# A change to a kernel

A Trainium2 kernel in raw Bass. Each change is traced through the code before it is run; then its result is given, and at the end why.

## The inputs

The reference program's inputs, by name, type and shape:

~~~text
L0_attn_x: float32 [8, 256, 128]
L0_attn_Wq: float32 [128, 1024]
L0_attn_Wk: float32 [128, 1024]
L0_attn_Wv: float32 [128, 256]
L0_attn_Wo: float32 [256, 128]
L0_attn_Wg: float32 [128, 8]
L0_attn_bg: float32 [8]
L0_attn_Wog: float32 [128, 256]
L0_ffn_weight: float32 [128, 128]
L0_ffn_bias: float32 [128]
L1_attn_q_w: float32 [128, 128]
L1_attn_q_b: float32 [128]
L1_attn_k_w: float32 [128, 128]
L1_attn_k_b: float32 [128]
L1_attn_v_w: float32 [128, 128]
L1_attn_v_b: float32 [128]
L1_attn_o_w: float32 [128, 128]
L1_attn_o_b: float32 [128]
L1_ffn_router_w: float32 [128, 16]
L1_ffn_wg_r: float32 [16, 128, 32]
L1_ffn_wu_r: float32 [16, 128, 32]
L1_ffn_wd_r: float32 [16, 32, 128]
L1_ffn_wg_s: float32 [2, 128, 64]
L1_ffn_wu_s: float32 [2, 128, 64]
L1_ffn_wd_s: float32 [2, 64, 128]
~~~

## The kernel

This version passes the check below. Parts that the changes do not touch are left out, as marked.

~~~python
from contextlib import ExitStack
import concourse.bass as bass
from concourse import mybir
ALU = mybir.AluOpType
ACT = mybir.ActivationFunctionType
AX = mybir.AxisListType
F32 = mybir.dt.float32
BF16 = mybir.dt.bfloat16
U32 = mybir.dt.uint32
RMAX = bass.bass_isa.ReduceOp.max
P = 128
B, S, D = 8, 256, 128
C = S // P
H, DV = 8, 32
GATE_NORM = 16.0
G2 = H * DV // P
HPB = P // DV
NH, HD = 16, 8
QG = 4
NE, ME = 16, 32
NBLK = 5
EPB = P // ME
EPS = 1e-5
FLT_MAX = 3.4028234663852886e38
FP8_MAX = 448.0
STEPS = 4
# ... lines 27 to 29 left out
    def spikes(cur):
        mem, n = np.float32(0.0), 0
        for _ in range(STEPS):
            reset = thr if mem > thr else np.float32(0.0)
            mem = np.float32(np.float32(np.float32(beta * mem) + cur) - reset)
            n += int(mem > thr)
        return n
# ... lines 37 to 47 left out
def wait_apart(eng, semaphore, value, met):
    value = value if isinstance(value, int) else eng.to_reg(value)
    eng.wait_ge(*met)
    eng.wait_ge(semaphore, value)
class Chain:
    def __init__(self, eng, sem, index, per):
        self.eng, self.sem, self.index, self.per, self.k = eng, sem, index, per, 0
    def link(self, ins):
        self.k += 1
        ins.then_inc(self.sem, 1)
    def meet(self):
        self.eng.wait_ge(self.sem, self.index * self.per + self.k)
    def __call__(self, ins, met=None):
        self.link(ins)
        value = self.index * self.per + self.k
        if met is None:
            self.eng.wait_ge(self.sem, value)
        else:
            wait_apart(self.eng, self.sem, value, met)
    def end(self):
        assert self.k == self.per, f"{self.k} links, {self.per} counted on"
def fused_layers(nc, a, out):
    x_dram = a["x"].rearrange("b (c p) d -> b p c d", p=P)
    out_dram = out.rearrange("b (c p) d -> b p c d", p=P)
    with ExitStack() as ctx:
        def sb(name, shape, dt=F32):
            return ctx.enter_context(nc.sbuf_tensor(name, shape, dt))
        def sem(name):
            return ctx.enter_context(nc.semaphore(name))
        wqT = sb("wqT", [P, H, P]); wkT = sb("wkT", [P, H, P])
        wvg = sb("wvg", [P, H * DV + H]); wog = sb("wog", [P, H * DV]); wo = sb("wo", [P, G2, D])
        rows = sb("rows", [P, H + 3 * D])
        cols = sb("cols", [P, 2])
        cst = sb("cst", [P, 3 * P + 4 + NE + H + (NBLK - 1) * P])
        ffw = sb("ffw", [P, D])
        wqkvo = sb("wqkvo", [P, 4, D])
        wr = sb("wr", [P, NE]); wup = sb("wup", [P, NBLK, 2, P]); wdn = sb("wdn", [P, NBLK, D])
        bg_r, fb_r = rows[:, 0:H], rows[:, H:H + D]
        vb_r, ob_r = rows[:, H + D:H + 2 * D], rows[:, H + 2 * D:H + 3 * D]
        ident, later, upto = cst[:, 0:P], cst[:, P:2 * P], cst[:, 2 * P:3 * P]
        gmask = cst[:, 3 * P:3 * P + 4]
        rev = cst[:, 3 * P + 4:3 * P + 4 + NE]
        head_of = cst[:, 3 * P + 4 + NE:3 * P + 4 + NE + H]
        esel = cst[0:3 * NE, 3 * P + 4 + NE + H:]
        identb = sb("identb", [P, P], BF16)
        shut = sb("shut", [P, P], BF16)
        eselb = sb("eselb", [3 * NE, (NBLK - 1) * P], BF16)
        amat = sb("amat", [P, H, P])
        wfT = sb("wfT", [P, D], BF16)
        half = sb("half", [P, 2])
        xa = sb("xa", [P, B * C, D])
        la = sb("la", [P, B * C, H])
        lz = sb("lz", [P, 4, B * C, H])
        cum = sb("cum", [P, 2, B * C, H])
        lp = sb("lp", [P, B * C, P], BF16)
        lpT = sb("lpT", [P, B * C, P], BF16); lnT = sb("lnT", [P, B * C, P], BF16)
        oneh = sb("oneh", [P, H, P], BF16)
        amax = sb("amax", [P, B])
        sw = sb("sw", [P, 4]); sx = sb("sx", [P, 4]); scl = sb("scl", [P, 1])
        wq_t = sb("wq_t", [P, 2, D])
        q8 = sb("q8", [P, B * C, D], BF16)
        xs = sb("xs", [P, 2, C, D]); xT = sb("xT", [P, 2, S])
        xTa = sb("xTa", [P, B, S])
        gT = sb("gT", [P, 2, H, S]); vs = sb("vs", [P, 2, C, H * DV])
        dd = sb("dd", [P, C, H, P]); pp = sb("pp", [P, C, H, P])
        laB = sb("laB", [P, H * DV]); wv = sb("wv", [P, H]); vw = sb("vw", [P, H * DV])
        el = sb("el", [P, G2, P]); ogt = sb("ogt", [P, G2, S]); st = sb("st", [P, H * DV])
        t0 = sb("t0", [P, G2, P]); t1 = sb("t1", [P, G2, P]); oT = sb("oT", [P, G2, S])
        rs = sb("rs", [P, C, D]); bn = sb("bn", [P, C, 6]); mv = sb("mv", [P, C, 2]); rstd = sb("rstd", [P, 2, C])
        qy = sb("qy", [P, C, D]); q8T = sb("q8T", [P, S], BF16)
        fb = sb("fb", [P, C, D], BF16)
        x2T = sb("x2T", [P, S]); cur = sb("cur", [P, 3, S])
# ... lines 120 to 128 left out
        x3T = sb("x3T", [P, 2, S]); cr = sb("cr", [P, C, D])
        lg = sb("lg", [P, 5, C, NE]); ls = sb("ls", [P, 4, C]); m8 = sb("m8", [P, C, 8]); two8 = sb("two8", [P, C, 8])
        comb = sb("comb", [P, C, NE])
        comb3 = sb("comb3", [P, C, 3, NE], BF16); crest = sb("crest", [P, C, NE])
        cT = sb("cT", [3 * NE, S], BF16); cB = sb("cB", [P, NBLK - 1, S])
        th = sb("th", [P, 2, S]); ha = sb("ha", [P, 2, S]); hb = sb("hb", [P, NBLK, S]); hc = sb("hc", [P, NBLK, S])
        yo = sb("yo", [P, 2, C, D])
        bank = [ctx.enter_context(nc.psum_tensor(f"bank{i}", [P, 512], F32)) for i in range(8)]
        two = [bank[0], bank[2]]
        wqk_in = sem("wqk_in"); w_in = sem("w_in"); w2_in = sem("w2_in"); c_in = sem("c_in"); cst_in = sem("cst_in")
        x0_in = [sem("x0_in_first"), sem("x0_in_second")]; x0T_ps = sem("x0T_ps"); x0T_sb = sem("x0T_sb"); z_ps = sem("z_ps"); z_sb = sem("z_sb")
        am_ps = sem("am_ps"); am_sb = sem("am_sb"); gate = sem("gate"); la_sb = sem("la_sb"); setup = sem("setup")
        half_sb = sem("half_sb")
        wmax = sem("wmax"); wmax_all = sem("wmax_all"); wf_sb = sem("wf_sb")
        xmax = sem("xmax"); xmax_all = sem("xmax_all"); dve_one = sem("dve_one"); act_one = sem("act_one")
        x_in = [sem("x_in_even"), sem("x_in_odd")]
        v_ps = sem("v_ps"); g_ps = sem("g_ps"); ax_ps = sem("ax_ps"); we_ps = sem("we_ps")
        og_ps = sem("og_ps"); s_ps = sem("s_ps"); st_ps = sem("st_ps"); o_ps = sem("o_ps"); y_ps = sem("y_ps")
        xT_sb = sem("xT_sb"); g_sb = sem("g_sb"); d_sb = sem("d_sb"); we_sb = sem("we_sb"); og_sb = sem("og_sb")
        st_sb = sem("st_sb"); v_sb = sem("v_sb"); p_sb = sem("p_sb"); oT_sb = sem("oT_sb"); r1_sb = sem("r1_sb")
        laB_sb = sem("laB_sb"); cum_ps = sem("cum_ps"); lp_sb = sem("lp_sb"); lp_ps = sem("lp_ps"); lpT_sb = sem("lpT_sb"); lpT2_sb = sem("lpT2_sb"); vw_sb = sem("vw_sb")
        mv_sb = sem("mv_sb"); rstd_sb = sem("rstd_sb"); c_oT = sem("c_oT"); c_ln = sem("c_ln"); c_pow = sem("c_pow")
        q8_sb = sem("q8_sb"); q8T_ps = sem("q8T_ps"); q8T_sb = sem("q8T_sb"); f_ps = sem("f_ps"); f_rd = sem("f_rd")
        x2_sb = sem("x2_sb"); x2T_ps = sem("x2T_ps"); x2T_sb = sem("x2T_sb"); qk_ps = sem("qk_ps"); qk_sb = sem("qk_sb")
        vv_ps = sem("vv_ps"); vv_sb = sem("vv_sb"); qk_n = sem("qk_n"); km_sb = sem("km_sb"); va_sb = sem("va_sb"); xo_sb = sem("xo_sb")
        sc_ps = sem("sc_ps"); e_sb = sem("e_sb"); pv_ps = sem("pv_ps"); tr_sb = sem("tr_sb"); aT_sb = sem("aT_sb")
        w_ps = sem("w_ps"); w_rd = sem("w_rd"); x3_sb = sem("x3_sb"); x3T_ps = sem("x3T_ps"); x3T_sb = sem("x3T_sb")
        lg_ps = sem("lg_ps"); lg_rd = sem("lg_rd"); lge = sem("lge"); cmb_sb = sem("cmb_sb"); cT_ps = sem("cT_ps")
        cT_sb = sem("cT_sb"); cB_ps = sem("cB_ps"); cB_sb = sem("cB_sb"); up_ps = sem("up_ps"); th_sb = sem("th_sb")
        hb_sb = sem("hb_sb"); hc_sb = sem("hc_sb"); dn_ps = sem("dn_ps"); dn_rd = sem("dn_rd"); yo_sb = sem("yo_sb")
        out_done = sem("out_done"); yo_free = sem("yo_free")
        amv_sb = sem("amv_sb"); ars_sb = sem("ars_sb"); cmv_sb = sem("cmv_sb"); crs_sb = sem("crs_sb")
        dmv_sb = sem("dmv_sb"); drs_sb = sem("drs_sb")
        k_q = sem("k_q"); k_a = sem("k_a"); k_lif = sem("k_lif"); k_n = sem("k_n"); k_c = sem("k_c")
        k_top = sem("k_top"); k_up = sem("k_up"); k_d = sem("k_d")
        c3_sb = sem("c3_sb"); k_c3 = sem("k_c3"); k_pa = sem("k_pa"); k_pc = sem("k_pc"); k_pd = sem("k_pd"); k_fin = sem("k_fin")
        def xg(k):
            return gT[:, 0].rearrange("p h t -> p (h t)")[:, k * B * C * D // 2:(k + 1) * B * C * D // 2].rearrange("p (n d) -> p n d", d=D)
        block = ctx.enter_context(nc.Block())
        def batches(eng, body):
            body(0, 0, False, False)
            body(1, 1, True, False)
            with eng.Fori(1, B // 2) as m:
                body(m * 2, 0, True, True)
                body(m * 2 + 1, 1, True, True)
        def steps(eng, body):
            body(-1, 1)
            body(0, 0)
            body(1, 1)
            with eng.Fori(1, B // 2 - 1) as m:
                body(m * 2, 0)
                body(m * 2 + 1, 1)
            for i in range(B - 2, B + 2):
                body(i, i % 2)
        def loads(b, par):
            return b * 8 - 8 * par + 16
        def alone(i):
            return isinstance(i, int) and i >= B
        def up_bank(i, k):
            return (7, 0, 1, 2, 3)[k] if alone(i) else (7, 6, 7, 7, 6)[k]
        def parts(i):
            if isinstance(i, int):
                return tuple(0 <= n < B for n in (i + 1, i, i - 1, i - 2))
            return True, True, True, True
        @block.sync
        def _(sp):
            sp.dma_start(cst[:], a["cst"]).then_inc(cst_in, 16)
            for k in range(2):
                sp.dma_start(xg(k), x_dram[k * B // 2:(k + 1) * B // 2].rearrange("b p c d -> p (b c) d")).then_inc(x0_in[k], 16)
# ... lines 198 to 202 left out
            def load(b, par, p1, p2):
                if p2:
                    sp.wait_ge(r1_sb, b - 1)
                sp.dma_start(xs[:, par], x_dram[bass.ds(b, 1)].rearrange("a p c d -> p (a c) d")).then_inc(x_in[par], 16)
            batches(sp, load)
            def store(b, par, p1, p2):
                sp.wait_ge(yo_sb, b + 1)
                sp.dma_start(out_dram[bass.ds(b, 1)].rearrange("a p c d -> p (a c) d"), yo[:, par]).then_inc(out_done, 16)
                sp.wait_ge(out_done, b * 16 + 16)
                sp.sem_inc(yo_free, 1)
# ... lines 213 to 215 left out
        def _(pe):
            pe.wait_ge(cst_in, 16)
            def x_transposes(k):
                pe.wait_ge(x0_in[k // (B // 4)], 16)
                for c in range(2 * C):
                    ins = nc.tensor.transpose(bank[k][:, c * P:(c + 1) * P],
                                              xg(k // (B // 4))[:, k % (B // 4) * 2 * C + c, :], ident)
                ins.then_inc(x0T_ps, 1)
# ... lines 224 to 240 left out
            def running_sums():
                pe.wait_ge(la_sb, 1)
                nc.tensor.matmul(bank[7][:, 0:B * C * H], upto, la[:].rearrange("p n h -> p (n h)"), start=True, stop=True)\
                    .then_inc(cum_ps, 1)
            def sums_by_row():
                pe.wait_ge(setup, 1)
                pe.wait_ge(lp_sb, 1)
                for k in range(2):
                    bt = bank[k][:, :].bitcast(BF16)
                    for n in range(B):
                        ins = nc.tensor.transpose(bt[:, n * P:(n + 1) * P], lp[:, k * B + n, :], identb[:])
                    ins.then_inc(lp_ps, 1)
                pe.wait_ge(lpT_sb, 1)
                pe.wait_ge(lpT2_sb, 1)
            def inside(b, par):
                pe.wait_ge(p_sb, b * 2 + 2)
                for c in range(C):
                    for g in range(G2):
                        for j in range(HPB):
                            h = g * HPB + j
                            ins = nc.tensor.matmul(bank[6][DV * j:DV * (j + 1), (c * G2 + g) * P:(c * G2 + g + 1) * P],
                                                   vs[:, par, c, h * DV:(h + 1) * DV], pp[:, c, h, :], start=True, stop=True)
            def across(b, par):
                pe.wait_ge(st_sb, b + 1)
                for g in range(G2):
                    for j in range(HPB):
                        h = g * HPB + j
                        ins = nc.tensor.matmul(bank[7][DV * j:DV * (j + 1), g * P:(g + 1) * P],
                                               st[:, h * DV:(h + 1) * DV], gT[:, par, h, P:S], start=True, stop=True)
                ins.then_inc(o_ps, 1)
            def out_proj(b):
                pe.wait_ge(oT_sb, b + 1)
                for c in range(C):
                    for g in range(G2):
                        ins = nc.tensor.matmul(bank[7][:, (2 + c) * P:(3 + c) * P], oT[:, g, c * P:(c + 1) * P], wo[:, g, :],
                                               start=(g == 0), stop=(g == G2 - 1))
                ins.then_inc(y_ps, 1)
            def attn(b, par, p1, p2):
                pe.wait_ge(xT_sb, b + 1)
                if p1:
                    pe.wait_ge(g_sb, b * 4)
# ... lines 282 to 291 left out
                for r in range(4):
                    if not p1 and r == 2:
                        running_sums()
                    if r == 1:
                        pe.wait_ge(v_sb, b + 1)
                    if r >= 2:
                        pe.wait_ge(g_sb, b * 4 + r - 1)
                    for k in range(2):
                        ins = nc.tensor.matmul(bank[5 - r % 2][:, k * S:(k + 1) * S], amat[:, 2 * r + k, :], xT[:, par, :],
                                               start=True, stop=True)
                    ins.then_inc(g_ps, 1)
                def decay(c):
                    if p1 or c:
                        pe.wait_ge(d_sb, b * 2 + c)
                    chunk = bass.ds(b * 2 + c, 1)
                    for h in range(H):
                        pair = bank[2 + h // 4][:, h % 4 * P:(h % 4 + 1) * P]
                        nc.tensor.matmul(pair, identb[:], shut[:], start=True, stop=False)
                        nc.tensor.matmul(pair, lnT[:, chunk, :].rearrange("p a s -> p (a s)"), oneh[:, h, :],
                                         start=False, stop=False)
                        ins = nc.tensor.matmul(pair, oneh[:, h, :], lpT[:, chunk, :].rearrange("p a t -> p (a t)"),
                                               start=False, stop=True)
                    ins.then_inc(ax_ps, 1)
                def scores(c):
                    if p1 or c:
                        pe.wait_ge(p_sb, b * 2 + c)
                    for k in range(2):
                        ins = nc.tensor.matmul(bank[k][:, :], xT[:, par, c * P:(c + 1) * P],
                                               gT[:, par, 4 * k:4 * k + 4, c * P:(c + 1) * P], start=True, stop=True)
                    ins.then_inc(s_ps, 1)
                if p1:
                    pe.wait_ge(oT_sb, b)
                for g in range(G2):
                    ins = nc.tensor.matmul(bank[6][:, g * S:(g + 1) * S], wog[:, g * P:(g + 1) * P], xT[:, par, :],
                                           start=True, stop=True)
                ins.then_inc(og_ps, 1)
                if not p1:
# ... lines 329 to 336 left out
                nc.tensor.matmul(bank[7][:, 256:256 + H], later, la[:, bass.ds(b * 2, 1), :].rearrange("p a h -> p (a h)"),
                                 start=True, stop=True)
                pe.wait_ge(laB_sb, b + 1)
                for g in range(G2):
                    ins = nc.tensor.matmul(bank[7][:, g * P:(g + 1) * P], laB[:, g * P:(g + 1) * P], upto,
# ... lines 342 to 344 left out
                scores(1)
                pe.wait_ge(vw_sb, b + 1)
                pe.wait_ge(x_in[par], loads(b, par))
                pe.wait_ge(we_sb, b + 1)
                nc.tensor.matmul(bank[7][:, 0:H * DV], xs[:, par, 0, :], vw[:], start=True, stop=True).then_inc(st_ps, 1)
            batches(pe, attn)
            pe.wait_ge(og_sb, B)
# ... lines 352 to 357 left out
            def score_half(i, par, g, half_):
                for q in (2 * half_, 2 * half_ + 1):
                    for c in range(C):
                        ins = nc.tensor.matmul(bank[q][:, c * S:(c + 1) * S],
                                               km[32 * q:32 * q + 32, par, g, c * P:(c + 1) * P],
                                               qn[32 * q:32 * q + 32, par, :], start=True, stop=True)
                ins.then_inc(sc_ps, 1)
            def score(i, par, g):
                if g == 0:
                    pe.wait_ge(km_sb, i + 1)
                for half_ in range(2):
                    n = i * 8 + 2 * g + half_ - 1
                    if not (isinstance(n, int) and n < 1):
                        pe.wait_ge(e_sb, n)
                    score_half(i, par, g, half_)
# ... lines 373 to 386 left out
            def step(i, par):
                ahead, core, behind, experts = parts(i)
                aa, cc, mm = i + 1, i - 1, i - 2
                def up(k):
                    bk = up_bank(i, k)
                    for n in range(2):
                        ins = nc.tensor.matmul(bank[bk][:, n * S:(n + 1) * S], wup[:, k, n, :], x3T[:, par, :], start=True, stop=True)
                    ins.then_inc(up_ps, 1)
                def spread(k):
                    for n in range(2):
                        ins = nc.tensor.matmul(bank[6][:, n * S:(n + 1) * S], eselb[:, (2 * k + n) * P:(2 * k + n + 1) * P],
                                               cT[:], start=True, stop=True)
                    ins.then_inc(cB_ps, 1)
# ... lines 400 to 430 left out
                if experts:
                    if up_bank(i, 2) == up_bank(i, 0):
                        pe.wait_ge(hb_sb, mm * NBLK + 1)
                    up(2)
                    if alone(i):
# ... lines 436 to 475 left out
                if experts:
                    pe.wait_ge(cB_sb, mm * 2 + 1)
                    spread(1)
                    if not alone(i):
                        pe.wait_ge(hb_sb, mm * NBLK + 3)
                        up(3)
                if ahead:
# ... lines 483 to 506 left out
                if experts:
                    pe.wait_ge(hb_sb, mm * NBLK + 5)
                    pe.wait_ge(cB_sb, mm * 2 + 2)
                    for c in range(C):
                        for k in range(NBLK):
                            if c == 0 and k:
                                pe.wait_ge(hc_sb, mm * (NBLK - 1) + k)
                            src = hc if k else hb
                            ins = nc.tensor.matmul(bank[6][:, c * P:(c + 1) * P], src[:, k, c * P:(c + 1) * P], wdn[:, k, :],
# ... lines 516 to 519 left out
        def _(act):
# ... lines 521 to 524 left out
            def take_xTa(k):
                act.wait_ge(x0T_ps, k + 1)
                nc.scalar.activation(xTa[:, 2 * k:2 * k + 2, :], bank[k][:, :].rearrange("p (b t) -> p b t", b=2), ACT.Copy)\
                    .then_inc(x0T_sb, 1)
            for k in range(B // 4):
                take_xTa(k)
            act.wait_ge(am_ps, 1)
            for k in range(2):
                ins = nc.scalar.activation(amat[:, 4 * k:4 * k + 4, :], bank[5 + k][:, :].rearrange("p (h d) -> p h d", h=4),
                                           ACT.Copy, scale=float(P) ** -0.5)
            ins.then_inc(am_sb, 1)
            for k in range(B // 4, B // 2):
                take_xTa(k)
            act.wait_ge(z_sb, 1)
            nc.scalar.activation(lz[:, 1], lz[:, 0], ACT.Abs, scale=1.0 / GATE_NORM).then_inc(act_one, 1)
            nc.scalar.activation(lz[:, 3], lz[:, 0], ACT.Relu, scale=-1.0 / GATE_NORM)
            act.wait_ge(act_one, 1)
            nc.scalar.activation(lz[:, 2], lz[:, 1], ACT.Exp, scale=-1.0).then_inc(act_one, 1)
            act.wait_ge(act_one, 2)
            nc.scalar.activation(lz[:, 1], lz[:, 2], ACT.Ln, bias=1.0).then_inc(gate, 1)
            def sums_by_row():
                act.wait_ge(lp_ps, 1)
                bt = bank[0][:, :].bitcast(BF16).rearrange("p (n t) -> p n t", n=B)
                nc.scalar.activation(lpT[:, 0:B, :], bt, ACT.Copy)
                nc.scalar.activation(lnT[:, 0:B, :], bt, ACT.Copy, scale=-1.0).then_inc(lpT_sb, 1)
            def attn(b, par, p1, p2):
                act.wait_ge(v_ps, b + 1)
                if p2:
                    act.wait_ge(o_ps, b - 1)
                    act.wait_ge(vw_sb, b - 1)
                nc.scalar.activation(vs[:, par], bank[4][:, :].rearrange("p (c n) -> p c n", c=C), ACT.Copy).then_inc(v_sb, 1)
                for r in range(4):
                    act.wait_ge(g_ps, b * 4 + r + 1)
                    nc.scalar.activation(gT[:, par, 2 * r:2 * r + 2, :],
                                         bank[5 - r % 2][:, :].rearrange("p (h t) -> p h t", h=2), ACT.Copy).then_inc(g_sb, 1)
                def decay(c):
                    act.wait_ge(ax_ps, b * 2 + c + 1)
                    if p1:
                        act.wait_ge(p_sb, b * 2 + c - 1)
                    for k in range(2):
                        ins = nc.scalar.activation(dd[:, c, 4 * k:4 * k + 4, :],
                                                   bank[2 + k][:, :].rearrange("p (h t) -> p h t", h=4), ACT.Exp)
                    ins.then_inc(d_sb, 1)
                if not p1:
                    sums_by_row()
                if p1:
                    act.wait_ge(vw_sb, b)
                    act.wait_ge(oT_sb, b)
                act.wait_ge(og_ps, b + 1)
                nc.scalar.activation(ogt[:], bank[6][:, :].rearrange("p (g t) -> p g t", g=G2), ACT.Tanh, scale=0.5)\
                    .then_inc(og_sb, 1)
                decay(0)
                act.wait_ge(we_ps, b + 1)
                nc.scalar.activation(wv[:], bank[7][:, 256:256 + H], ACT.Exp)
                nc.scalar.activation(el[:], bank[7][:, 0:256].rearrange("p (g t) -> p g t", g=G2), ACT.Exp).then_inc(we_sb, 1)
                decay(1)
                act.wait_ge(st_ps, b + 1)
                if p1:
                    act.wait_ge(o_ps, b)
                nc.scalar.activation(st[:], bank[7][:, 0:H * DV], ACT.Copy).then_inc(st_sb, 1)
            batches(act, attn)
            def exps(i, par, g, halves=(0, 1)):
                n = i * 4 + g - 1
                if 0 in halves and not (isinstance(n, int) and n < 1):
                    act.wait_ge(pv_ps, n)
                for h_ in halves:
                    act.wait_ge(sc_ps, i * 8 + 2 * g + h_ + 1)
                    for q in (2 * h_, 2 * h_ + 1):
                        ins = nc.scalar.activation(ee[:, g % 2, q], bank[q][:, :].rearrange("p (c t) -> p c t", c=C),
                                                   ACT.Exp, scale=1.0 / (STEPS * STEPS * float(HD) ** 0.5))
                    ins.then_inc(e_sb, 1)
            def step(i, par):
                ahead, core, behind, experts = parts(i)
                aa, cc, mm = i + 1, i - 1, i - 2
                def tanh(k, bk):
                    act.wait_ge(up_ps, mm * NBLK + k + 1)
                    if k >= 2:
                        act.wait_ge(hb_sb, mm * NBLK + k - 1)
                    nc.scalar.activation(th[:, k % 2], bank[bk][:, 0:S], ACT.Tanh, scale=0.5).then_inc(th_sb, 1)
                def spread(k):
                    act.wait_ge(cB_ps, mm * 2 + k + 1)
                    nc.scalar.activation(cB[:, 2 * k:2 * k + 2], bank[6][:, :].rearrange("p (n t) -> p n t", n=2),
                                         ACT.Copy).then_inc(cB_sb, 1)
                if core:
                    exps(i, par, 0, (0,))
# ... lines 610 to 613 left out
                if ahead:
                    act.wait_ge(q8T_ps, aa + 1)
                    if not (isinstance(i, int) and i < 0):
                        act.wait_ge(f_ps, aa)
                    nc.scalar.activation(q8T[:], bank[5][:, 0:P].bitcast(BF16), ACT.Copy).then_inc(q8T_sb, 1)
                if experts:
                    tanh(1, up_bank(i, 1))
                if core:
                    exps(i, par, 1)
                if experts:
# ... lines 624 to 627 left out
                    act.wait_ge(cT_ps, mm + 1)
                    nc.scalar.activation(cT[:], bank[6][0:3 * NE, 0:P].bitcast(BF16), ACT.Copy).then_inc(cT_sb, 1)
                    spread(0)
                if ahead:
                    act.wait_ge(x2T_ps, aa + 1)
                    if not (isinstance(i, int) and i < 0):
                        act.wait_ge(vv_ps, aa)
                    nc.scalar.activation(x2T[:], bank[5][:, 0:S], ACT.Copy).then_inc(x2T_sb, 1)
                if core:
                    exps(i, par, 2)
# ... lines 638 to 649 left out
                if behind:
                    act.wait_ge(x3T_ps, cc + 1)
                    nc.scalar.activation(x3T[:, 1 - par], bank[5][:, 0:S], ACT.Copy).then_inc(x3T_sb, 1)
                if core:
                    exps(i, par, 3)
# ... lines 655 to 664 left out
            steps(act, step)
        @block.gpsimd
        def _(gp):
            nc.gpsimd.memset(half[:], -0.5).then_inc(half_sb, 1)
            nc.gpsimd.memset(va[:], 0.0).then_inc(half_sb, 1)
            gp.wait_ge(half_sb, 2)
            nc.gpsimd.memset(va[:, :, :, :, HD:HD + 1], float(STEPS)).then_inc(half_sb, 1)
            gp.wait_ge(half_sb, 3)
            def take_xT(b, par, p1, p2):
                if p2:
                    wait_apart(gp, s_ps, b * 2 - 2, (half_sb, 3))
                nc.gpsimd.tensor_copy(xT[:, par, :], xTa[:, bass.ds(b, 1), :].rearrange("p a t -> p (a t)")).then_inc(xT_sb, 1)
            gp.wait_ge(x0T_sb, 1)
            take_xT(0, 0, False, False)
            gp.wait_ge(wmax, 1)
            nc.gpsimd.partition_all_reduce(sw[:, 1:2], sw[:, 0:1], P, RMAX).then_inc(wmax_all, 1)
            gp.wait_ge(la_sb, 1)
            def rsqrt(var, tmp, dst, chain, done):
                chain(nc.gpsimd.tensor_scalar(tmp, var, EPS, None, ALU.add))
                nc.gpsimd.tensor_tensor(dst, tmp, half[:, 0:C], ALU.pow).then_inc(done, 1)
            def norm1(b):
                wait_apart(gp, mv_sb, b + 1, (half_sb, 3))
                ch = Chain(gp, c_pow, b, 1)
                rsqrt(mv[:, :, 1], rstd[:, 0], rstd[:, 1], ch, rstd_sb)
                ch.end()
            def attn(b, par, p1, p2):
                if p1:
                    take_xT(b, par, p1, p2)
                    gp.wait_ge(we_ps, b)
                nc.gpsimd.tensor_copy(laB[:].rearrange("p (h v) -> p h v", h=H),
                                      la[:, bass.ds(b * 2 + 1, 1), :].rearrange("p a h -> p (a h)").unsqueeze(2)
                                      .to_broadcast([P, H, DV])).then_inc(laB_sb, 1)
                if p1:
                    norm1(b - 1)
                gp.wait_ge(we_sb, b + 1)
                gp.wait_ge(v_sb, b + 1)
                if p1:
                    gp.wait_ge(st_ps, b)
                nc.gpsimd.tensor_tensor(vw[:].rearrange("p (h v) -> p h v", h=H),
                                        vs[:, par, 0, :].rearrange("p (h v) -> p h v", h=H),
                                        wv[:].unsqueeze(2).to_broadcast([P, H, DV]), ALU.mult).then_inc(vw_sb, 1)
            batches(gp, attn)
            norm1(B - 1)
            gp.wait_ge(xmax, 1)
            nc.gpsimd.partition_all_reduce(sx[:, 1:2], sx[:, 0:1], P, RMAX).then_inc(xmax_all, 1)
            def step(i, par):
                ahead, core, behind, experts = parts(i)
                aa, cc, mm = i + 1, i - 1, i - 2
                def weigh(k):
                    gp.wait_ge(hb_sb, mm * NBLK + k + 1)
                    gp.wait_ge(cB_sb, mm * 2 + (k - 1) // 2 + 1)
                    nc.gpsimd.tensor_tensor(hc[:, k], hb[:, k], cB[:, k - 1], ALU.mult).then_inc(hc_sb, 1)
                if experts:
                    wait_apart(gp, cmb_sb, mm + 1, (half_sb, 3))
                    ch = Chain(gp, k_c3, mm, 3)
                    ch(nc.gpsimd.tensor_copy(comb3[:, :, 0], comb[:]))
                    ch(nc.gpsimd.tensor_tensor(crest[:], comb[:], comb3[:, :, 0], ALU.subtract), met=(half_sb, 3))
                    ch(nc.gpsimd.tensor_copy(comb3[:, :, 1], crest[:]))
                    nc.gpsimd.tensor_tensor(comb3[:, :, 2], crest[:], comb3[:, :, 1], ALU.subtract).then_inc(c3_sb, 1)
                    ch.end()
                if ahead:
                    wait_apart(gp, amv_sb, aa + 1, (half_sb, 3))
                    rsqrt(amv[:, :, 1], ars[:, 0], ars[:, 1], Chain(gp, k_pa, aa, 1), ars_sb)
                if experts:
                    weigh(1)
                if ahead:
                    wait_apart(gp, x2_sb, aa + 1, (half_sb, 3))
                    nc.gpsimd.tensor_tensor(xa[:, bass.ds(aa * 2, 2), :], arA[:], ob_r.unsqueeze(1).to_broadcast([P, C, D]),
                                            ALU.add).then_inc(xo_sb, 1)
                if behind:
                    wait_apart(gp, cmv_sb, cc + 1, (half_sb, 3))
                    rsqrt(cmv[:, :, 1], crs[:, 0], crs[:, 1], Chain(gp, k_pc, cc, 1), crs_sb)
                if experts:
                    for k in range(2, NBLK):
                        weigh(k)
                if experts:
                    wait_apart(gp, dmv_sb, mm + 1, (half_sb, 3))
                    ch = Chain(gp, k_pd, mm, 2)
                    ch(nc.gpsimd.tensor_scalar(drs[:, 0], dmv[:, :, 1], EPS, None, ALU.add))
                    ch(nc.gpsimd.tensor_tensor(drs[:, 1], drs[:, 0], half[:, 0:C], ALU.pow), met=(half_sb, 3))
                    ch.end()
                    wait_apart(gp, yo_free, mm + 1, (half_sb, 3))
                    for c in range(C):
                        ins = nc.gpsimd.tensor_scalar(yo[:, par, c:c + 1, :], drA[:, c:c + 1, :], dmv[:, c, 0:1], drs[:, 1, c:c + 1],
                                                      ALU.subtract, ALU.mult)
                    ins.then_inc(yo_sb, 1)
            steps(gp, step)
        @block.vector
        def _(dve):
            V = nc.vector
            def quantize(ch, src, scale, y, m, dst):
                ch(V.tensor_scalar(y, src, scale, FP8_MAX, ALU.mult, ALU.min))
                ch(V.tensor_scalar(m.bitcast(U32), y.bitcast(U32), 0x7F800000, None, ALU.bitwise_and))
                ch(V.tensor_scalar(m, m, 2.0 ** -6, 1.5 * 2.0 ** 20, ALU.max, ALU.mult))
                ch(V.scalar_tensor_tensor(y, y, -FP8_MAX, m, ALU.max, ALU.add))
                return V.tensor_tensor(dst, y, m, ALU.subtract)
            def scale_of(ch, s):
                ch(V.tensor_scalar(s[:, 0:1], s[:, 1:2], 1e-12, None, ALU.max))
                ch(V.reciprocal(s[:, 1:2], s[:, 0:1]))
                ch(V.tensor_scalar(s[:, 2:3], s[:, 1:2], FP8_MAX, FP8_MAX, ALU.mult, ALU.min))
                ch(V.reciprocal(s[:, 3:4], s[:, 2:3]))
            one = Chain(dve, dve_one, 0, 100)
            dve.wait_ge(cst_in, 16)
            V.tensor_copy(eselb[:], esel)
            V.tensor_scalar(shut[:], later, -1e30, None, ALU.mult)
            V.tensor_copy(oneh[:], head_of.unsqueeze(2).to_broadcast([P, H, P]))
            V.tensor_copy(identb[:], ident).then_inc(setup, 1)
            one(V.memset(lp[:], 0.0))
            dve.wait_ge(c_in, 32)
            dve.wait_ge(z_ps, 1)
            V.tensor_tensor(lz[:, 0], bank[7][:, 0:B * C * H].rearrange("p (n h) -> p n h", h=H),
                            bg_r.unsqueeze(1).to_broadcast([P, B * C, H]), ALU.add).then_inc(z_sb, 1)
            dve.wait_ge(w_in, 16 * 3)
            one(V.tensor_scalar(wo[:], wo[:], 0.5, None, ALU.mult))
            V.tensor_reduce(sw[:, 0:1], ffw[:], AX.X, ALU.max, apply_absolute_value=True).then_inc(wmax, 1)
            dve.wait_ge(gate, 1)
            V.scalar_tensor_tensor(la[:], lz[:, 3], -1.0, lz[:, 1], ALU.mult, ALU.subtract).then_inc(la_sb, 1)
            dve.wait_ge(cum_ps, 1)
            l32 = bank[7][:, 0:B * C * H].rearrange("p (n h) -> p n h", h=H)
            one(V.tensor_copy(lp[:, :, 0:H], l32))
            one(V.tensor_tensor(cum[:, 0], l32, lp[:, :, 0:H], ALU.subtract))
            one(V.tensor_copy(lp[:, :, H:2 * H], cum[:, 0]))
            one(V.tensor_tensor(cum[:, 1], cum[:, 0], lp[:, :, H:2 * H], ALU.subtract))
            V.tensor_copy(lp[:, :, 2 * H:3 * H], cum[:, 1]).then_inc(lp_sb, 1)
            dve.wait_ge(lp_ps, 2)
            bt = bank[1][:, :].bitcast(BF16).rearrange("p (n t) -> p n t", n=B)
            V.tensor_copy(lpT[:, B:2 * B, :], bt)
            V.tensor_scalar(lnT[:, B:2 * B, :], bt, -1.0, None, ALU.mult).then_inc(lpT2_sb, 1)
            dve.wait_ge(wmax_all, 1)
            scale_of(one, sw)
            ins = quantize(one, ffw[:], sw[:, 2:3], wq_t[:, 0], wq_t[:, 1], wfT[:])
            ins.then_inc(setup, 1)
            dve.wait_ge(w2_in, 16 * 5)
            V.tensor_scalar(wdn[:, 0, :], wdn[:, 0, :], 0.5, None, ALU.mult).then_inc(wf_sb, 1)
            def stats(ch, r, bnb, mvb, mv_done):
                for c in range(C):
                    ins = V.bn_stats(bnb[:, c, :], r[:, c, :])
                ch(ins, met=(c_in, 32))
                for c in range(C):
                    ins = V.bn_aggr(mvb[:, c, :], bnb[:, c, :])
                ins.then_inc(mv_done, 1)
            def scaled(r, mvb, rs_, rs_ready, index, to):
                dve.wait_ge(rs_ready, index + 1)
                for c in range(C):
                    ins = V.tensor_scalar(to(c), r[:, c:c + 1, :], mvb[:, c, 0:1], rs_[:, 1, c:c + 1], ALU.subtract, ALU.mult)
                return ins
            def gate_out(b):
# ... lines 812 to 819 left out
                ch(V.tensor_tensor(t1[:], t0[:], intra[:, 1], ALU.add))
                V.scalar_tensor_tensor(oT[:, :, P:S], ogt[:, :, P:S], 1.0, t1[:], ALU.add, ALU.mult).then_inc(oT_sb, 1)
                ch.end()
            def residual(b, par):
                dve.wait_ge(y_ps, b + 1)
                V.tensor_tensor(rs[:], bank[7][:, 256:512].rearrange("p (c d) -> p c d", c=C), xs[:, par], ALU.add)\
                    .then_inc(r1_sb, 1)
                dve.wait_ge(r1_sb, b + 1)
                ch = Chain(dve, c_ln, b, 3)
                stats(ch, rs, bn, mv, mv_sb)
                return ch
            def normal(b, ch):
                ch(scaled(rs, mv, rstd, rstd_sb, b, lambda c: xa[:, bass.ds(b * 2 + c, 1), :]))
                ch.link(V.tensor_reduce(amax[:, bass.ds(b, 1)], xa[:, bass.ds(b * 2, 2), :], AX.XY, ALU.max,
                                        apply_absolute_value=True))
                ch.end()
            def attn(b, par, p1, p2):
                if p1:
                    gate_out(b - 1)
                    ch = residual(b - 1, 1 - par)
                for c in range(C):
                    dve.wait_ge(s_ps, b * 2 + c + 1)
                    dve.wait_ge(d_sb, b * 2 + c + 1)
                    for k in range(2):
                        ins = V.tensor_tensor(pp[:, c, 4 * k:4 * k + 4, :], bank[k][:, :].rearrange("p (h t) -> p h t", h=4),
                                              dd[:, c, 4 * k:4 * k + 4, :], ALU.mult)
                    ins.then_inc(p_sb, 1)
                    if p1 and c == 0:
                        normal(b - 1, ch)
# ... lines 849 to 858 left out
            def quant(n, b0, b1):
                y, m = (gT[:, k].rearrange("p h t -> p (h t)")[:, 0:(b1 - b0) * S].rearrange("p (c d) -> p c d", d=D)
                        for k in range(2))
                ch = Chain(dve, k_q, n, 4)
                quantize(ch, xa[:, b0 * C:b1 * C, :], sx[:, 2:3], y, m, q8[:, b0 * C:b1 * C, :]).then_inc(q8_sb, 1)
                ch.end()
            def take_ffn(aa):
                dve.wait_ge(f_ps, aa + 1)
                V.scalar_tensor_tensor(fb[:], bank[5][:, 0:S].rearrange("p (c d) -> p c d", c=C), scl[:, 0:1],
                                       fb_r.unsqueeze(1).to_broadcast([P, C, D]), ALU.mult, ALU.add).then_inc(f_rd, 1)
            def ffn_end(aa):
                if not (isinstance(aa, int) and aa < 1):
                    dve.wait_ge(x2T_ps, aa)
                    dve.wait_ge(xo_sb, aa)
                scaled(qy, amv, ars, ars_sb, aa, lambda c: arA[:, c:c + 1, :]).then_inc(x2_sb, 1)
            def take_v(aa):
                dve.wait_ge(vv_ps, aa + 1)
                V.tensor_tensor(cur[:, 2, :].rearrange("p (c d) -> p c d", c=C),
                                bank[5][:, 0:S].rearrange("p (c d) -> p c d", c=C),
                                vb_r.unsqueeze(1).to_broadcast([P, C, D]), ALU.add).then_inc(vv_sb, 1)
            def over(n, lo, hi):
                to, before = (n1, n2) if n % 2 == 0 else (n2, n1)
                if n == 0:
                    return V.tensor_scalar(to[:, lo:hi], cur[:, lo:hi], thr[0], None, ALU.is_gt)
                return V.scalar_tensor_tensor(to[:, lo:hi], cur[:, lo:hi], thr[n], before[:, lo:hi], ALU.is_gt, ALU.add)
            def spikes_qk(aa, par):
                if not (isinstance(aa, int) and aa < 2):
                    dve.wait_ge(sc_ps, aa * 8 - 8)
                if not (isinstance(aa, int) and aa < 1):
                    dve.wait_ge(km_sb, aa)
                V.scalar_tensor_tensor(qn[:, par], cur[:, 0], thr[3], n1[:, 0], ALU.is_gt, ALU.add)
                V.scalar_tensor_tensor(kn[:], cur[:, 1], thr[3], n1[:, 1], ALU.is_gt, ALU.add).then_inc(qk_n, 1)
            def spikes_v(aa, par):
                if not (isinstance(aa, int) and aa < 2):
                    dve.wait_ge(pv_ps, aa * 4 - 4)
                V.scalar_tensor_tensor(va[:, par, :, :, 0:HD], cur[:, 2].rearrange("p (c h d) -> p c h d", c=C, h=NH), thr[3],
                                       n1[:, 2].rearrange("p (c h d) -> p c h d", c=C, h=NH), ALU.is_gt, ALU.add)\
                    .then_inc(va_sb, 1)
            def turn(i, pair):
                dve.wait_ge(pv_ps, i * 4 + 2 * pair + 2)
                if not (isinstance(i, int) and i < 1):
                    dve.wait_ge(aT_sb, i)
                V.transpose(tq[:, 2 * pair:2 * pair + 2].rearrange("p g b r -> p (g b r)"), bank[4][:, :]).then_inc(tr_sb, 1)
            def attention_sum(cc):
                dve.wait_ge(w_ps, cc + 1)
                dve.wait_ge(xo_sb, cc + 1)
                V.tensor_tensor(cr[:], bank[5][:, 0:S].rearrange("p (c d) -> p c d", c=C), xa[:, bass.ds(cc * 2, 2), :], ALU.add)\
                    .then_inc(w_rd, 1)
            def project_b(cc, par):
                scaled(cr, cmv, crs, crs_sb, cc, lambda c: crA[:, par, c:c + 1, :]).then_inc(x3_sb, 1)
            def per_token(t):
                return t.unsqueeze(2).to_broadcast([P, C, NE])
            def route_begin(cc):
                dve.wait_ge(lg_ps, cc + 1)
                V.tensor_copy(lg[:, 0], bank[5][:, 0:C * NE].rearrange("p (c e) -> p c e", c=C)).then_inc(lg_rd, 1)
            def route_largest(cc):
                wait_apart(dve, lg_rd, cc + 1, (c_in, 32))
                for c in range(C):
                    ins = V.max(m8[:, c, :], lg[:, 0, c, :])
                return ins
            def route_less():
                V.tensor_copy(two8[:, :, 0:2], m8[:, :, 0:2])
                return V.tensor_tensor(lg[:, 1], lg[:, 0], per_token(m8[:, :, 0]), ALU.subtract)
            def route_mark():
                for c in range(C):
                    ins = V.match_replace(lg[:, 4, c, :], two8[:, c, :], lg[:, 0, c, :], FLT_MAX)
                return ins
            def route_pick(cc):
                dve.wait_ge(lge, cc + 1)
                V.tensor_reduce(ls[:, 0], lg[:, 2], AX.X, ALU.add)
                return V.scalar_tensor_tensor(lg[:, 3], lg[:, 4], FLT_MAX, lg[:, 2], ALU.is_ge, ALU.mult)
            def route_sum():
                return V.tensor_reduce(ls[:, 1], lg[:, 3], AX.X, ALU.add)
            def route_norm():
                return V.scalar_tensor_tensor(ls[:, 2], ls[:, 0], 1e-9, ls[:, 1], ALU.mult, ALU.add)
            def route_inverse():
                return V.reciprocal(ls[:, 3], ls[:, 2])
            def route_weights():
                V.scalar_tensor_tensor(comb[:], lg[:, 3], 0.5, per_token(ls[:, 3]), ALU.mult, ALU.mult).then_inc(cmb_sb, 1)
            def gated(cc, k, bk):
                dve.wait_ge(th_sb, cc * NBLK + k + 1)
                V.scalar_tensor_tensor(ha[:, k % 2], th[:, k % 2], 1.0, bank[bk][:, 0:S], ALU.add, ALU.mult)\
                    .then_inc(k_d, 1)
            def hidden(cc, k, bk):
                dve.wait_ge(k_d, cc * NBLK + k + 1)
                V.tensor_tensor(hb[:, k], ha[:, k % 2], bank[bk][:, S:2 * S], ALU.mult).then_inc(hb_sb, 1)
            def expert_sum(mm, par):
                dve.wait_ge(dn_ps, mm + 1)
                if not (isinstance(mm, int) and mm < 1):
                    dve.wait_ge(yo_sb, mm)
                V.tensor_tensor(drA[:], bank[6][:, 0:S].rearrange("p (c d) -> p c d", c=C), crA[:, par], ALU.add).then_inc(dn_rd, 1)
            def means(r, bnb):
                for c in range(C):
                    ins = V.bn_stats(bnb[:, c, :], r[:, c, :])
                return ins
            def variances(mvb, bnb, mv_done):
                for c in range(C):
                    ins = V.bn_aggr(mvb[:, c, :], bnb[:, c, :])
                ins.then_inc(mv_done, 1)
# ... lines 958 to 1095 left out
def kernel(**inputs):
    import numpy as np
    import concourse.bacc as bacc
    from concourse.bass_utils import run_bass_kernel_spmd
    w = {k: np.asarray(v) for k, v in inputs.items()}
    heads = lambda m: m.reshape(D, H, P).transpose(2, 1, 0)
    wide = lambda m: m.transpose(1, 0, 2).reshape(D, -1)
    blocks = lambda m: m.reshape(-1, P, D).transpose(1, 0, 2)
    gates = np.concatenate([wide(w["L1_ffn_wg_s"]), wide(w["L1_ffn_wg_r"])], 1).reshape(D, NBLK, 1, P)
    ups = np.concatenate([wide(w["L1_ffn_wu_s"]), wide(w["L1_ffn_wu_r"])], 1).reshape(D, NBLK, 1, P)
    p = np.arange(P)
    esel = np.zeros((P, NBLK - 1, EPB, ME), np.float32)
    for row in range(3 * NE):
        e = row % NE
        esel[row, e // EPB, e % EPB, :] = 1.0
    cst = np.concatenate([
        np.eye(P), p[:, None] > p[None, :], p[:, None] <= p[None, :],
        (p[:, None] // HD) % QG == np.arange(QG)[None, :],
        np.broadcast_to(np.arange(NE, 0, -1)[None, :], (P, NE)),
        (p[:, None] % H == np.arange(H)[None, :]) & (p[:, None] < 3 * H),
        esel.reshape(P, -1)], 1).astype(np.float32)
    arrays = {
        "x": w["L0_attn_x"],
        "cst": cst,
        "rows": np.broadcast_to(np.concatenate([w["L0_attn_bg"], w["L0_ffn_bias"], w["L1_attn_v_b"], w["L1_attn_o_b"]])[None, :],
                                (P, H + 3 * D)),
        "cols": np.stack([w["L1_attn_q_b"], w["L1_attn_k_b"]], 1),
        "wqT": heads(w["L0_attn_Wq"]), "wkT": heads(w["L0_attn_Wk"]),
        "wvg": np.concatenate([w["L0_attn_Wv"], w["L0_attn_Wg"]], 1),
        "wog": w["L0_attn_Wog"], "wo": blocks(w["L0_attn_Wo"]),
        "ffw": w["L0_ffn_weight"].T,
        "wqkvo": np.stack([w["L1_attn_q_w"], w["L1_attn_k_w"], w["L1_attn_v_w"], w["L1_attn_o_w"]], 1),
        "wr": w["L1_ffn_router_w"],
        "wup": np.concatenate([gates, ups], 2),
        "wdn": np.concatenate([blocks(w["L1_ffn_wd_s"].reshape(-1, D)), blocks(w["L1_ffn_wd_r"].reshape(-1, D))], 1),
    }
    arrays = {k: np.ascontiguousarray(v) for k, v in arrays.items()}
    nc = bacc.Bacc("TRN2", target_bir_lowering=False, num_devices=1)
    aps = {k: nc.dram_tensor(k + "_dram", v.shape, mybir.dt.from_np(v.dtype), kind="ExternalInput").ap()
           for k, v in arrays.items()}
    out = nc.dram_tensor("out_dram", (B, S, D), F32, kind="ExternalOutput").ap()
# ... lines 1137 to 1140 left out
~~~

## The check

Each version is built for the chip and then run in the instruction-level simulator with its race detector on. The run must end, and the outputs must be finite and agree with the reference within bounds. A version can fail by a data race, a semaphore race, a deadlock, NaN or inf, wrong values, a read of memory that it has not written, or a refusal by the build. The simulator fills memory that was never written with NaN and refuses most reads of bytes that still belong to an earlier tile.

## Change 1, to the kernel above

~~~diff
--- before.py
+++ after.py
@@ -78,7 +78,7 @@
         wvg = sb("wvg", [P, H * DV + H]); wog = sb("wog", [P, H * DV]); wo = sb("wo", [P, G2, D])
         rows = sb("rows", [P, H + 3 * D])
         cols = sb("cols", [P, 2])
-        cst = sb("cst", [P, 3 * P + 4 + NE + H + (NBLK - 1) * P])
+        cst = sb("cst", [P, 3 * P + 6 + H + (NBLK - 1) * P])
         ffw = sb("ffw", [P, D])
         wqkvo = sb("wqkvo", [P, 4, D])
         wr = sb("wr", [P, NE]); wup = sb("wup", [P, NBLK, 2, P]); wdn = sb("wdn", [P, NBLK, D])
@@ -86,9 +86,9 @@
         vb_r, ob_r = rows[:, H + D:H + 2 * D], rows[:, H + 2 * D:H + 3 * D]
         ident, later, upto = cst[:, 0:P], cst[:, P:2 * P], cst[:, 2 * P:3 * P]
         gmask = cst[:, 3 * P:3 * P + 4]
-        rev = cst[:, 3 * P + 4:3 * P + 4 + NE]
-        head_of = cst[:, 3 * P + 4 + NE:3 * P + 4 + NE + H]
-        esel = cst[0:3 * NE, 3 * P + 4 + NE + H:]
+        signs = cst[:, 3 * P + 4:3 * P + 6]
+        head_of = cst[:, 3 * P + 6:3 * P + 6 + H]
+        esel = cst[0:3 * NE, 3 * P + 6 + H:]
         identb = sb("identb", [P, P], BF16)
         shut = sb("shut", [P, P], BF16)
         eselb = sb("eselb", [3 * NE, (NBLK - 1) * P], BF16)
@@ -100,8 +100,8 @@
         lz = sb("lz", [P, 4, B * C, H])
         cum = sb("cum", [P, 2, B * C, H])
         lp = sb("lp", [P, B * C, P], BF16)
-        lpT = sb("lpT", [P, B * C, P], BF16); lnT = sb("lnT", [P, B * C, P], BF16)
-        oneh = sb("oneh", [P, H, P], BF16)
+        lpT = sb("lpT", [P, B * C, P], BF16); fromT = sb("fromT", [P, B * C, P], BF16)
+        toT = sb("toT", [P, C, H, P], BF16)
         amax = sb("amax", [P, B])
         sw = sb("sw", [P, 4]); sx = sb("sx", [P, 4]); scl = sb("scl", [P, 1])
         wq_t = sb("wq_t", [P, 2, D])
@@ -146,7 +146,7 @@
         og_ps = sem("og_ps"); s_ps = sem("s_ps"); st_ps = sem("st_ps"); o_ps = sem("o_ps"); y_ps = sem("y_ps")
         xT_sb = sem("xT_sb"); g_sb = sem("g_sb"); d_sb = sem("d_sb"); we_sb = sem("we_sb"); og_sb = sem("og_sb")
         st_sb = sem("st_sb"); v_sb = sem("v_sb"); p_sb = sem("p_sb"); oT_sb = sem("oT_sb"); r1_sb = sem("r1_sb")
-        laB_sb = sem("laB_sb"); cum_ps = sem("cum_ps"); lp_sb = sem("lp_sb"); lp_ps = sem("lp_ps"); lpT_sb = sem("lpT_sb"); lpT2_sb = sem("lpT2_sb"); vw_sb = sem("vw_sb")
+        laB_sb = sem("laB_sb"); cum_ps = sem("cum_ps"); lp_sb = sem("lp_sb"); lp_ps = sem("lp_ps"); to_sb = sem("to_sb"); lpT_sb = sem("lpT_sb"); lpT2_sb = sem("lpT2_sb"); vw_sb = sem("vw_sb")
         mv_sb = sem("mv_sb"); rstd_sb = sem("rstd_sb"); c_oT = sem("c_oT"); c_ln = sem("c_ln"); c_pow = sem("c_pow")
         q8_sb = sem("q8_sb"); q8T_ps = sem("q8T_ps"); q8T_sb = sem("q8T_sb"); f_ps = sem("f_ps"); f_rd = sem("f_rd")
         x2_sb = sem("x2_sb"); x2T_ps = sem("x2T_ps"); x2T_sb = sem("x2T_sb"); qk_ps = sem("qk_ps"); qk_sb = sem("qk_sb")
@@ -304,13 +304,12 @@
                     if p1 or c:
                         pe.wait_ge(d_sb, b * 2 + c)
                     chunk = bass.ds(b * 2 + c, 1)
-                    for h in range(H):
-                        pair = bank[2 + h // 4][:, h % 4 * P:(h % 4 + 1) * P]
-                        nc.tensor.matmul(pair, identb[:], shut[:], start=True, stop=False)
-                        nc.tensor.matmul(pair, lnT[:, chunk, :].rearrange("p a s -> p (a s)"), oneh[:, h, :],
-                                         start=False, stop=False)
-                        ins = nc.tensor.matmul(pair, oneh[:, h, :], lpT[:, chunk, :].rearrange("p a t -> p (a t)"),
-                                               start=False, stop=True)
+                    pe.wait_ge(to_sb, b * 2 + c + 1)
+                    for k in range(2):
+                        nc.tensor.matmul(bank[2 + k][:, :], identb[:], shut[:].unsqueeze(1).to_broadcast([P, 4, P]),
+                                         start=True, stop=False)
+                        ins = nc.tensor.matmul(bank[2 + k][:, :], fromT[:, chunk, :].rearrange("p a s -> p (a s)"),
+                                               toT[:, c, 4 * k:4 * k + 4, :], start=False, stop=True)
                     ins.then_inc(ax_ps, 1)
                 def scores(c):
                     if p1 or c:
@@ -546,7 +545,7 @@
                 act.wait_ge(lp_ps, 1)
                 bt = bank[0][:, :].bitcast(BF16).rearrange("p (n t) -> p n t", n=B)
                 nc.scalar.activation(lpT[:, 0:B, :], bt, ACT.Copy)
-                nc.scalar.activation(lnT[:, 0:B, :], bt, ACT.Copy, scale=-1.0).then_inc(lpT_sb, 1)
+                nc.scalar.activation(fromT[:, 0:B, :], bt, ACT.Identity, scale=signs[:, 0:1], bias=signs[:, 1:2]).then_inc(lpT_sb, 1)
             def attn(b, par, p1, p2):
                 act.wait_ge(v_ps, b + 1)
                 if p2:
@@ -682,6 +681,11 @@
             def rsqrt(var, tmp, dst, chain, done):
                 chain(nc.gpsimd.tensor_scalar(tmp, var, EPS, None, ALU.add))
                 nc.gpsimd.tensor_tensor(dst, tmp, half[:, 0:C], ALU.pow).then_inc(done, 1)
+            def sums_to(b, c):
+                wait_apart(gp, ax_ps, b * 2 + c - 1, (lpT2_sb, 1))
+                nc.gpsimd.tensor_tensor(toT[32:64, c], lpT[32:64, bass.ds(b * 2 + c, 1), :].rearrange("p a t -> p (a t)")
+                                        .unsqueeze(1).to_broadcast([32, H, P]),
+                                        head_of[32:64].unsqueeze(2).to_broadcast([32, H, P]), ALU.mult).then_inc(to_sb, 1)
             def norm1(b):
                 wait_apart(gp, mv_sb, b + 1, (half_sb, 3))
                 ch = Chain(gp, c_pow, b, 1)
@@ -690,6 +694,10 @@
             def attn(b, par, p1, p2):
                 if p1:
                     take_xT(b, par, p1, p2)
+                    wait_apart(gp, xT_sb, b + 1, (lpT2_sb, 1))
+                    sums_to(b, 0)
+                    sums_to(b, 1)
+                    wait_apart(gp, to_sb, b * 2 + 2, (lpT2_sb, 1))
                     gp.wait_ge(we_ps, b)
                 nc.gpsimd.tensor_copy(laB[:].rearrange("p (h v) -> p h v", h=H),
                                       la[:, bass.ds(b * 2 + 1, 1), :].rearrange("p a h -> p (a h)").unsqueeze(2)
@@ -767,7 +775,8 @@
             dve.wait_ge(cst_in, 16)
             V.tensor_copy(eselb[:], esel)
             V.tensor_scalar(shut[:], later, -1e30, None, ALU.mult)
-            V.tensor_copy(oneh[:], head_of.unsqueeze(2).to_broadcast([P, H, P]))
+            for c in range(C):
+                V.tensor_copy(toT[:, c], head_of.unsqueeze(2).to_broadcast([P, H, P]))
             V.tensor_copy(identb[:], ident).then_inc(setup, 1)
             one(V.memset(lp[:], 0.0))
             dve.wait_ge(c_in, 32)
@@ -785,11 +794,16 @@
             one(V.tensor_tensor(cum[:, 0], l32, lp[:, :, 0:H], ALU.subtract))
             one(V.tensor_copy(lp[:, :, H:2 * H], cum[:, 0]))
             one(V.tensor_tensor(cum[:, 1], cum[:, 0], lp[:, :, H:2 * H], ALU.subtract))
-            V.tensor_copy(lp[:, :, 2 * H:3 * H], cum[:, 1]).then_inc(lp_sb, 1)
+            one(V.tensor_copy(lp[:, :, 2 * H:3 * H], cum[:, 1]))
+            V.tensor_copy(lp[:, :, 32:32 + 3 * H], lp[:, :, 0:3 * H]).then_inc(lp_sb, 1)
+            dve.wait_ge(lpT_sb, 1)
+            for c in range(C):
+                V.tensor_tensor(toT[32:64, c], lpT[32:64, c, :].unsqueeze(1).to_broadcast([32, H, P]),
+                                head_of[32:64].unsqueeze(2).to_broadcast([32, H, P]), ALU.mult).then_inc(to_sb, 1)
             dve.wait_ge(lp_ps, 2)
             bt = bank[1][:, :].bitcast(BF16).rearrange("p (n t) -> p n t", n=B)
             V.tensor_copy(lpT[:, B:2 * B, :], bt)
-            V.tensor_scalar(lnT[:, B:2 * B, :], bt, -1.0, None, ALU.mult).then_inc(lpT2_sb, 1)
+            V.tensor_scalar(fromT[:, B:2 * B, :], bt, signs[:, 0:1], signs[:, 1:2], ALU.mult, ALU.add).then_inc(lpT2_sb, 1)
             dve.wait_ge(wmax_all, 1)
             scale_of(one, sw)
             ins = quantize(one, ffw[:], sw[:, 2:3], wq_t[:, 0], wq_t[:, 1], wfT[:])
@@ -1111,8 +1125,8 @@
     cst = np.concatenate([
         np.eye(P), p[:, None] > p[None, :], p[:, None] <= p[None, :],
         (p[:, None] // HD) % QG == np.arange(QG)[None, :],
-        np.broadcast_to(np.arange(NE, 0, -1)[None, :], (P, NE)),
-        (p[:, None] % H == np.arange(H)[None, :]) & (p[:, None] < 3 * H),
+        -1.0 * (p[:, None] < 32), (p[:, None] >= 32) & (p[:, None] < 32 + 3 * H),
+        (p[:, None] % H == np.arange(H)[None, :]) & (p[:, None] % 32 < 3 * H) & (p[:, None] < 64),
         esel.reshape(P, -1)], 1).astype(np.float32)
     arrays = {
         "x": w["L0_attn_x"],
~~~

### Trace

1. The hunks, in order.
- `cst` goes from 924 to 3·128+6+8+512 = 910 columns.
- `rev` is dropped. `signs` takes columns 388:390, `head_of` 390:398, and `esel` 398 onward.
- `lnT` becomes `fromT` (same shape). `oneh` [P,8,128] becomes `toT` [P,2,8,128] BF16.
- There is a new semaphore `to_sb`.
- PE `decay` now does two matmuls per bank over 512 columns, banks 2 and 3, after a wait on `to_sb`.
- ACT writes `fromT[:, 0:B]` with Identity and pointer scale and bias.
- gpsimd gets `sums_to`, called twice per trip when p1, with waits on `xT_sb`, `ax_ps`, `lpT2_sb` and `to_sb`.
- DVE fills `toT` twice, copies `lp` columns 0:24 to 32:56, waits on `lpT_sb`, writes `toT[32:64, c]`, and makes its half of `fromT` with two pointer scalars.
- The host `cst` changes to match.

2. Host layout. The concatenation is 128+128+128+4+1+1+8+512 = 910, where esel is 4·4·32 = 512. This equals the tile width, and `esel` begins at 384+6+8 = 398 on both sides. `rev` has no use in any printed line; the route functions use `match_replace`. A use in left-out lines cannot be excluded.

3. Do the two matmuls still give L[t] − L[s]?
- After the transpose, row r<24 of `lpT` holds part r//8 of head r%8. Rows 32..55 repeat rows 0..23, and other rows are zero because of `V.memset(lp[:], 0.0)`.
- `fromT` rows 0..31 are −1·x+0. Rows 32..55 are 0·x+1 (the zero may be −0.0, and the sum is still 1). The rest are zero.
- `head_of` is one where p%8 = h, p%32 < 24 and p < 64. So `toT` rows 0..23 are one-hot, rows 32..55 are one-hot times `lpT`, and rows 64..127 are zero.
- The product at [s, h, t] is −(three parts of head h at s) + (three parts at t). The old pair of matmuls formed the same sum, with `shut` added. Every operand is BF16-exact, since the products are by 0, 1 or −1.

4. PSUM groups. `bank[2 + k][:, :]` is 512 fp32 columns, one bank. The first matmul has `start=True` over the whole bank and all quadrants, and the second accumulates on the same columns. The Trainium skill's PSUM page says that a first-flag matmul clears bits for the whole bank × quadrants. One group per bank therefore meets that rule. The moving operand `shut[:].unsqueeze(1).to_broadcast([P, 4, P])` streams 4·128 = 512 columns, the allowed maximum.

5. Are the new operands legal?
- `signs` is a pair of fp32 [P,1] columns in SBUF. The skill's ScalarE page allows pointer scale and bias, and the VectorE page asks two pointer scalars to share a dtype; they do.
- Each tensor_tensor on DVE reads `lpT[32:64]` and `head_of[32:64]`, both starting at partition 32, so the differing-quadrant hazard does not arise.
- gpsimd `sums_to` touches only SBUF, and its output is partitions 32:64 as well.

6. Is `cst` loaded when ACT reads `signs`? PE passes `pe.wait_ge(cst_in, 16)` before any transpose, and ACT waits `act.wait_ge(lp_ps, 1)`. That chain orders the load before the read. gpsimd reads `head_of` after `lpT2_sb`, from DVE, which waited `cst_in`.

7. DVE setup, traced.
- `one(V.tensor_copy(lp[:, :, 2 * H:3 * H], cum[:, 1]))` now waits for itself, so the copy to 32:56 reads finished columns. `lp_sb` moves to that copy, and PE waits for it before transposing. The extra link only shifts `k`; the printed lines call no `end()` on `one`.
- Next `dve.wait_ge(lpT_sb, 1)`. Could it hang? ACT raises it after `lp_ps` ≥ 1, which PE raises after the first eight transposes and before its waits on `lpT_sb` and `lpT2_sb`. ACT's earlier waits in trip 0 (`v_ps`, `g_ps`, then `lp_ps`) ask nothing of DVE beyond `la_sb` and `lp_sb`, both already issued. The exact place of PE's call to `sums_by_row` is left out.
- ACT writes `lpT[:, 0:B]` before the `fromT` instruction that increments. ACT is strict FIFO by the skill, so chunks 0 and 1 are written when DVE reads them.
- The full `toT` copies precede `one(V.memset(lp[:], 0.0))`, whose wait drains them before the `toT[32:64]` rewrites.

8. Trip b=0. DVE increments `to_sb` to 2, and PE `decay(0)` waits 1, `decay(1)` waits 2. gpsimd skips `sums_to` because p1 is false. Rows outside 32:64 come from the setup copies, earlier on DVE than `to_sb`. `fromT` and `lpT` are covered by `lpT_sb` and `lpT2_sb`.

9. Trip b=1. Does gpsimd overwrite a slot still being read? Slot 0 waits `ax_ps` ≥ 1·2+0−1 = 1, which is `decay(0)` of b=0; slot 1 waits ≥ 2, which is `decay(1)` of b=0. Those matmuls are the last readers. The increments take `to_sb` to 3 and 4, and PE waits 3 and 4. For b=4 the waits are 7 and 8 and `to_sb` becomes 9 and 10. For b=7 they are 13 and 14, giving 15 and 16. The formulas agree with PE's `b * 2 + c + 1` on each trip.

10. Could a gpsimd increment of `to_sb` mix with a DVE one? `sums_to` first waits `(lpT2_sb, 1)`, which DVE raises after its two `to_sb` writes. So 3 cannot precede 2. After that, gpsimd is the only incrementer, with c=0 before c=1. At trip end `wait_apart(gp, to_sb, b * 2 + 2, ...)` is met exactly by its own two.

11. Does gpsimd read `lpT` chunks 2..15 after they are written? Chunks 0..7 are ACT's and 8..15 DVE's. `lpT2_sb` follows DVE's `lpT_sb` wait, so one wait covers both halves. `lpT` is not rewritten in any printed line.

12. Is there a cycle through the new gpsimd waits? In trip b gpsimd waits for `ax_ps` = 2b, made by `decay(1)` of b−1. That needs `to_sb` 2b, given in gpsimd's trip b−1 (or by DVE), and `d_sb` 2b−1 from ACT `decay(0)`. ACT `decay(0)` there waits `p_sb` 2b−3, a product of trip b−2. DVE products for b−1 need at most `norm1(b-2)`, issued in gpsimd's trip b−1. `take_xT(b)` precedes the new waits, so PE can enter trip b. `laB` and `vw` for b−1 are already issued. The placement of `decay(0)` and `decay(1)` is in left-out lines 329–336 and 342–344, but no event of gpsimd's trip b is needed by trip b−1's decays in the printed code.

13. Space. `toT` adds 2048 bytes per partition and `cst` gives back 56, so growth is 1992 bytes. Lines 120–128 hold further tiles, so the total cannot be formed. The growth is small, but an unseen tight margin remains a small risk.

14. Weighing. No fault was found in values, order, counts or operand rules. The riskiest new access is gpsimd's overwrite of `toT[32:64, c]` while PE may still stream it. `wait_apart(gp, ax_ps, b * 2 + c - 1, (lpT2_sb, 1))` closes it, and PE's `to_sb` wait closes the other direction. The forecast is that the version passes, with SBUF space and the unseen lines as the remaining doubt.

Verdict before the run: it passes the check (chance of passing: 84 in 100).

### Result

The version passed the check.

## Why change 1 passed

A near version failed with a data race:

~~~text
RaceCondition: Serialization hazard (Pool instruction with Q7 core 2 reading SBUF partitions 32-47 then Pool instruction with Q7 core 0 reading SBUF partitions 32-47): the earlier instruction is Pool instruction #15 and engine Pool is only synchronized with Pool instructions through #11 when the current instruction issues; two Q7 cores both reading, or both writing, the same 16 SBUF partitions at the same time can corrupt data and hang the Pool engine (seen on trn2 hardware). Make the Pool engine wait for the earlier instruction's completion before it issues the current one.
Earlier instruction:
[cut]
~~~

From that version to this one:

~~~diff
--- before.py
+++ after.py
@@ -695,4 +695,8 @@
                 if p1:
                     take_xT(b, par, p1, p2)
+                    wait_apart(gp, xT_sb, b + 1, (lpT2_sb, 1))
+                    sums_to(b, 0)
+                    sums_to(b, 1)
+                    wait_apart(gp, to_sb, b * 2 + 2, (lpT2_sb, 1))
                     gp.wait_ge(we_ps, b)
                 nc.gpsimd.tensor_copy(laB[:].rearrange("p (h v) -> p h v", h=H),
@@ -700,6 +704,4 @@
                                       .to_broadcast([P, H, DV])).then_inc(laB_sb, 1)
                 if p1:
-                    sums_to(b, 0)
-                    sums_to(b, 1)
                     norm1(b - 1)
                 gp.wait_ge(we_sb, b + 1)
~~~

The riskiest place is on the Pool queue itself. `sums_to` works on partitions 32 to 63, and the Q7 cores are counted from the operand's start partition, so core 0 handles 32-47 there. A 128-partition instruction has core 2 on 32-47. Two cores both reading, or both writing, the same 16 partitions must not overlap, and the GPSIMD page says consecutive Pool instructions are not a barrier.

The near version issued `sums_to(b, 0)` right after the `laB` copy, and its waits on `lpT2_sb` and `ax_ps` did not show that the copy was done. The message has core 2 reading 32-47 first and core 0 second, so the later instruction is a `sums_to`. The earlier one is likely the `laB` copy; the printed part of the message does not name the pair.

The passing version moves the pair up and fences it on both sides. `wait_apart(gp, xT_sb, b + 1, (lpT2_sb, 1))` waits for `take_xT(b)`. Each core takes its shares in order, so the previous trip's `vw` is done too. `wait_apart(gp, to_sb, b * 2 + 2, (lpT2_sb, 1))` holds the `laB` copy until both `sums_to` are complete. Between themselves the two start at 32, so each core keeps its own partitions. The rule comes from the message.

On a chip. No chip run of this version is shown, and a pass in the simulator leaves that open.

The trace in hindsight. The pass was reached without the deciding reason. Step 5 checked only that `sums_to` touches SBUF and starts at partition 32; no step asked which Q7 core serves 32-47. Step 10 quoted the `to_sb` wait, but only for its count, and placed it falsely "at trip end": it stands before the `laB` copy, and that place is what fences the pair.

Step 14 names the overwrite of `toT` under PE as the riskiest access. That access is closed as the step says, yet the near version broke elsewhere, in a pair no step considered.

Step 7 also says that ACT's waits ask nothing of DVE beyond `la_sb` and `lp_sb`; `lp_ps` needs `setup` as well, through `pe.wait_ge(setup, 1)`, which is harmless because DVE raises it earlier. The recounted values hold: 910 columns, waits 13 and 14 at b=7, growth of 1992 bytes. The pass settles the space doubt of step 13 and, for the simulator, those resting on left-out lines in steps 2, 7 and 12.

To carry over. When a Pool instruction starting at a partition other than 0 is placed among 128-partition Pool instructions, recount the Q7 cores from each operand's start and look for a completion wait both before and after it.
